# A change to a kernel

A Trainium2 kernel in raw Bass. Each change is traced through the code before it is run; then its result is given, and at the end why.

## The inputs

From the reference program:

~~~python
kernel_name = 'mk_seq_preln_d1_jaxref_r2_b5c8cb'
~~~

The reference program's inputs, by name, type and shape:

~~~text
L0_attn_x: float32 [4, 2048, 512]
L0_attn_conv_w: float32 [512, 1, 4]
L0_attn_conv_b: float32 [512]
L0_attn_Win: float32 [512, 80]
L0_attn_b_in: float32 [80]
L0_attn_Wout: float32 [16, 512]
L0_attn_b_out: float32 [512]
L0_attn_A_log: float32 [16]
L0_ffn_w_router: float32 [512, 64]
L0_ffn_b_router: float32 [64]
L0_ffn_we_gate: float32 [64, 512, 256]
L0_ffn_we_up: float32 [64, 512, 256]
L0_ffn_we_down: float32 [64, 256, 512]
L0_ffn_ws_gate: float32 [512, 256]
L0_ffn_ws_up: float32 [512, 256]
L0_ffn_ws_down: float32 [256, 512]
~~~

## The kernel

This version passes the check below. Parts that the changes do not touch are left out, as marked.

~~~python
from contextlib import ExitStack
import concourse.bass as bass
from concourse import mybir
ALU = mybir.AluOpType
ACT = mybir.ActivationFunctionType
AX = mybir.AxisListType
F32 = mybir.dt.float32
F32R = mybir.dt.float32r
BF16 = mybir.dt.bfloat16
I32 = mybir.dt.int32
U32 = mybir.dt.uint32
P = 128
B, L, D = 4, 2048, 512
T = B * L
DC = D // P
N_STATE, TAPS = 16, 4
PROJ = 3 * N_STATE
E, F, TOPK = 64, 256, 8
# ... lines 19 to 24 left out
ROW = D + E
# ... lines 26 to 28 left out
SUB = 4
# ... lines 30 to 42 left out
def constants(nc, k):
    with ExitStack() as ctx:
# ... lines 45 to 55 left out
        made = ctx.enter_context(nc.semaphore("consts_made"))
        cleared = ctx.enter_context(nc.semaphore("consts_cleared"))
        dve_made = ctx.enter_context(nc.semaphore("consts_dve_made"))
        R = B * N_STATE
        block = ctx.enter_context(nc.Block())
        @block.gpsimd
        def _(pool):
            nc.gpsimd.memset(k.bias_raw[:], 0.0).then_inc(cleared, 1)
# ... lines 64 to 82 left out
        def _(dve):
            nc.vector.memset(k.zeros[:], 0.0).then_inc(dve_made, 1)
            nc.vector.memset(k.wout_raw[:], 0.0).then_inc(dve_made, 1)
# ... lines 86 to 99 left out
            nc.vector.tensor_scalar(is_first[:], block_f[:], 0.0, float((SUB - 1) * L - P), ALU.is_equal, ALU.mult)
# ... lines 101 to 103 left out
            nc.vector.tensor_scalar(step[:], in_group[:], 0.0, float(P - SUB * L), ALU.is_equal, ALU.mult)
            dve.drain()
            nc.vector.scalar_tensor_tensor(out=step[:], in0=step[:], scalar=float(L), in1=is_first[:], op0=ALU.add,
# ... lines 107 to 110 left out
        def _(sp):
            sp.wait_ge(dve_made, 1)
            sp.dma_start(k.router_bias[:], k.b_router.partition_broadcast(P)).then_inc(k.wout_loaded, 16)
            sp.dma_start(k.rows[T:T + P, :], k.zeros[:]).then_inc(k.zeros_stored, 16)
            sp.dma_start(k.out[T:T + P, :], k.zeros[:, 0:D]).then_inc(k.zeros_stored, 16)
def ssm_inputs(nc, k):
    QT = 4
    QL = L // QT
    HB = 64
    with ExitStack() as ctx:
        def sb(name, shape, dt=F32):
            return ctx.enter_context(nc.sbuf_tensor(name, shape, dt))
        def ps(name, shape, dt=F32):
            return ctx.enter_context(nc.psum_tensor(name, shape, dt))
        def sem(name):
            return ctx.enter_context(nc.semaphore("a_" + name))
        x_in = sb("a_x", [P, 2, SUB, D])
# ... lines 128 to 132 left out
        xn = sb("a_xn", [P, SUB, D])
        xT_high = sb("a_xT_high", [P, DC, L + 2], F32R)
# ... lines 135 to 168 left out
        NT = L // P
        H = L // 2
        def keep_last(eng, half, late):
            at, to, first = HB * half, B * N_STATE * late + N_STATE * (B - 1), half + H * late
# ... lines 173 to 175 left out
        def _(sp):
            def load_wout():
                states = B * N_STATE
                for b in range(B):
                    for at in (0, states):
                        sp.dma_start(k.wout_raw[at + N_STATE * b:at + N_STATE * (b + 1), b, :], k.Wout) \
                            .then_inc(k.wout_loaded, 16)
                for at in (states, states + 32):
                    for b in range(B):
                        sp.dma_start(k.bias_raw[at:at + 1, b, :], k.b_out.unsqueeze(0)).then_inc(k.wout_loaded, 16)
# ... lines 186 to 193 left out
            def load_delta(half):
                rows = k.proj[half, 0].rearrange("b n l -> (b n) l")
                for late in range(2):
                    at = B * N_STATE * late
                    sp.dma_start(k.delta_parts[at:at + N_STATE * (B - 1), half, :],
                                 rows[0:N_STATE * (B - 1), H * late:H * late + H]).then_inc(k.delta_loaded, 16)
            peeled(sp, B, batch)
            sp.wait_ge(proj_stored, 96 * (B - 1))
            for half in range(2):
                load_delta(half)
            sp.wait_ge(proj_ready, QT * B - 1)
            for half in range(2):
                keep_last(sp, half, 0)
            sp.wait_ge(proj_ready, QT * B)
            sp.wait_ge(last_set, B)
# ... lines 209 to 211 left out
        def _(pool):
            with pool.Fori(0, B * QT // 2) as n:
# ... lines 214 to 217 left out
        def _(v):
            for x in (xT_high, xT_low):
                for at in (0, L + 1):
                    nc.vector.memset(x[:, :, at:at + 1].bitcast(F32), 0.0).then_inc(edges, 1)
            nc.vector.memset(proj[HB:P, L:L + 1], 0.0).then_inc(edges, 1)
# ... lines 223 to 236 left out
            def keep_low(b, q, s):
# ... lines 238 to 241 left out
                nc.vector.tensor_tensor(xT_low[:, :, at:at + P], turned[s][:], xT_high[:, :, at:at + P].bitcast(F32),
                                        ALU.subtract).then_inc(xT_low_ready, 1)
            def split_weights():
# ... lines 245 to 262 left out
                nc.vector.tensor_tensor(wtap_low[:], wtap[:], wtap_high[:].bitcast(F32), ALU.subtract)
                v.drain().then_inc(w_ready, 1)
            def batch(b):
                for q in range(QT):
                    next_b, next_q = (b, q + 1) if q + 1 < QT else (b + 1, 0)
                    begun = isinstance(b, int) and b == 0 and q == 0
                    more = (not isinstance(next_b, int) or next_b < B) and not begun
# ... lines 270 to 287 left out
            peeled(v, B, batch)
        @block.tensor
        def _(pe):
# ... lines 291 to 329 left out
            peeled(pe, B, batch)
            for part in range(4):
                project(B - 1, QT - 1, part)
        @block.scalar
        def _(act):
# ... lines 335 to 342 left out
            for j, w in enumerate((k.ws_gate, k.ws_up)):
# ... lines 344 to 354 left out
            def keep_high(b, q, s):
# ... lines 356 to 358 left out
                nc.scalar.copy(xT_high[:, :, at:at + P], turned[s][:]).then_inc(xT_high_ready, 1)
# ... lines 360 to 368 left out
            def store(b):
                act.drain()
                nc.scalar.copy(proj[0:PROJ, L - 1:L], b48[:]).then_inc(last_set, 1)
                act.wait_ge(last_set, b + 1)
                last = isinstance(b, int) and b == B - 1
                for j in range(1 if last else 0, 3):
                    for half in range(2):
                        at = HB * half + N_STATE * j
                        act.dma_start(k.proj[half, j, b], proj[at:at + N_STATE, half:L + half]) \
                            .then_inc(k.last_stored if last else proj_stored, 16)
            def batch(b):
                for q in range(QT):
                    last = isinstance(b, int) and b == B - 1 and q == QT - 1
# ... lines 382 to 395 left out
                    if isinstance(b, int) and b == 0 and q == 2:
                        act.wait_ge(k.shared_loaded, 16 * 4)
                        nc.scalar.copy(k.w_gu_high[:], k.w_gu[:])
                    if isinstance(b, int) and b == 0 and q == 3:
                        nc.scalar.copy(k.w_down_high[:], k.w_down[:])
            normalize(0, 0, 0)
            peeled(act, B, batch)
            keep_product(B - 1, QT - 2)
            keep_product(B - 1, QT - 1)
            store(B - 1)
def scan_states(nc, k):
    R = B * N_STATE
    H = L // 2
    with ExitStack() as ctx:
        def sb(name, shape, dt=F32):
            return ctx.enter_context(nc.sbuf_tensor("s_" + name, shape, dt))
        def sem(name):
            return ctx.enter_context(nc.semaphore("s_" + name))
        part = sb("part", [P, 2, 2, H])
        delta = sb("delta", [P, H])
        half_col = sb("half_col", [P, 1])
        minus_one = sb("minus_one", [P, 1])
        carry = sb("carry", [P, 1])
        a_log = sb("a_log", [P, 1])
        e_a = sb("e_a", [P, 1])
        is_big = sb("is_big", [P, 1])
        is_small = sb("is_small", [P, 1])
        a_safe = sb("a_safe", [P, 1])
        neg_e_a = sb("neg_e_a", [P, 1])
        scale_big = sb("scale_big", [P, 1])
        neg_small = sb("neg_small", [P, 1])
        sixth = sb("sixth", [P, 1])
        t0 = sb("t0", [P, H])
        t1 = sb("t1", [P, H])
        t2 = sb("t2", [P, H])
        t3 = sb("t3", [P, H])
        t4 = sb("t4", [P, H])
        a_loaded = sem("a_loaded")
        w_high_ready = sem("w_high_ready")
# ... lines 435 to 440 stand in the diff
        small_ready = sem("small_ready")
        delta_ready = sem("delta_ready")
        bc_ready = sem("bc_ready")
        act_step = sem("act_step")
        log_ready = sem("log_ready")
        softplus_ready = sem("softplus_ready")
        block = ctx.enter_context(nc.Block())
        bm, cm = (part[:, j, 0, :] for j in range(2))
        @block.sync
        def _(sp):
            for at in range(0, P, N_STATE):
                sp.dma_start(a_log[at:at + N_STATE, :], k.A_log.unsqueeze(1)).then_inc(a_loaded, 16)
            def load(j, half, sem):
                rows = k.proj[half, j].rearrange("b n l -> (b n) l")
                for late in range(2):
                    sp.dma_start(part[R * late:R * late + R, j - 1, half, :],
                                 rows[:, H * late:H * late + H]).then_inc(sem, 16)
            sp.wait_ge(k.last_stored, 16 * 4)
            for j in (1, 2):
                for half in range(2):
                    load(j, half, loaded_bc)
            sp.wait_ge(k.zeros_stored, 32)
        @block.gpsimd
# ... lines 464 to 477 stand in the diff
            pool.wait_ge(loaded_bc, 16 * 8)
            for x in range(2):
                nc.gpsimd.tensor_tensor(part[:, x, 0, :], part[:, x, 0, :], part[:, x, 1, :],
# ... lines 481 to 486 stand in the diff
            nc.scalar.activation(t1[:], t0[:], ACT.Sigmoid).then_inc(act_step, 1)
            act.drain()
# ... lines 489 to 497 stand in the diff
            nc.scalar.activation(t2[:], t0[:], ACT.Identity, scale=sixth[:], bias=half_col[:]).then_inc(affine_ready, 1)
            act.drain()
            nc.scalar.activation(t4[:], t1[:], ACT.Identity, scale=2.0, bias=minus_one[:]).then_inc(affine_ready, 1)
            act.wait_ge(product_ready, 1)
            nc.scalar.activation(t2[:], t2[:], ACT.Identity, scale=is_small[:], bias=is_small[:]).then_inc(affine_ready, 1)
            for late in range(2):
                act.wait_ge(states_made, late + 1)
                for copy in range(2):
                    nc.scalar.copy(k.states[0:R, copy, H * late:H * late + H],
# ... lines 507 to 512 stand in the diff
            v.drain()
            nc.vector.tensor_tensor(k.w_gu_low[:], k.w_gu[:], k.w_gu_high[:].bitcast(F32), ALU.subtract)
            nc.vector.tensor_tensor(k.w_down_low[:], k.w_down[:], k.w_down_high[:].bitcast(F32), ALU.subtract)
            v.wait_ge(exp_ready, 1)
            nc.vector.tensor_scalar(is_big[:], e_a[:], A_EPS, None, ALU.is_ge)
            nc.vector.tensor_scalar(is_small[:], e_a[:], A_EPS, None, ALU.is_lt)
            nc.vector.tensor_scalar(neg_e_a[:], e_a[:], -1.0, None, ALU.mult).then_inc(small_ready, 1)
            nc.vector.tensor_scalar(neg_small[:], e_a[:], A_EPS, -1.0, ALU.min, ALU.mult)
            v.drain()
            nc.vector.tensor_tensor(a_safe[:], e_a[:], is_small[:], ALU.max)
            nc.vector.tensor_scalar(sixth[:], neg_small[:], 1.0 / 6.0, None, ALU.mult).then_inc(small_ready, 1)
            v.drain()
            nc.vector.reciprocal(scale_big[:], a_safe[:])
            v.drain()
            nc.vector.tensor_scalar(scale_big[:], scale_big[:], is_big[:], -1.0, ALU.mult, ALU.mult)
            v.wait_ge(log_ready, 2)
            nc.vector.reciprocal(t4[:], t3[:])
            v.drain()
            nc.vector.scalar_tensor_tensor(out=t4[:], in0=t4[:], scalar=-1.0, in1=t1[:], op0=ALU.add, op1=ALU.mult)
            v.drain()
            nc.vector.scalar_tensor_tensor(out=t4[:], in0=t4[:], scalar=-1.0, in1=t2[:], op0=ALU.add, op1=ALU.add)
            v.drain()
            nc.vector.scalar_tensor_tensor(out=t0[:], in0=delta[:], scalar=0.0, in1=t4[:], op0=ALU.max,
                                           op1=ALU.subtract).then_inc(softplus_ready, 1)
            v.drain()
            v.wait_ge(act_step, 2)
            nc.vector.tensor_scalar(t3[:], t1[:], -1.0, 1.0, ALU.mult, ALU.add)
            v.drain()
            nc.vector.reciprocal(t3[:], t3[:])
            v.wait_ge(affine_ready, 1)
            nc.vector.scalar_tensor_tensor(out=t2[:], in0=t2[:], scalar=neg_small[:], in1=t0[:], op0=ALU.mult,
                                           op1=ALU.mult).then_inc(product_ready, 1)
            v.drain()
            v.wait_ge(affine_ready, 2)
            nc.vector.tensor_tensor(t1[:], t1[:], t3[:], ALU.mult)
            nc.vector.scalar_tensor_tensor(out=t4[:], in0=t4[:], scalar=scale_big[:], in1=t3[:], op0=ALU.mult,
                                           op1=ALU.mult)
# ... lines 550 to 556 left out
            nc.vector.tensor_tensor_scan(t2[0:R, :], t1[0:R, :], t4[0:R, :], 0.0, ALU.mult, ALU.add)
            v.drain()
            nc.vector.tensor_copy(carry[R:P, :], t2[0:R, H - 1:H])
            nc.vector.tensor_tensor(t3[0:R, :], cm[0:R], t2[0:R, :], ALU.mult).then_inc(states_made, 1)
            v.drain()
            nc.vector.tensor_tensor_scan(t2[R:P, :], t1[R:P, :], t4[R:P, :], carry[R:P, :], ALU.mult, ALU.add)
            v.drain()
            nc.vector.tensor_tensor(t0[0:R, :], cm[R:P], t2[R:P, :], ALU.mult).then_inc(states_made, 1)
            v.drain()
            for late in range(2):
                cols = slice(H * late, H * late + H)
                v.wait_ge(high_ready, 2 * late + 1)
                nc.vector.tensor_tensor(k.states[R:P, 0, cols], t3[0:R, :] if late == 0 else t0[0:R, :],
                                        k.states[0:R, 0, cols].bitcast(F32), ALU.subtract)
def token_tiles(nc, k):
    G = L // P
    with ExitStack() as ctx:
        def sb(name, shape, dt=F32):
            return ctx.enter_context(nc.sbuf_tensor("t_" + name, shape, dt))
        def ps(name, shape, dt=F32):
            return ctx.enter_context(nc.psum_tensor("t_" + name, shape, dt))
        def sem(name):
            return ctx.enter_context(nc.semaphore("t_" + name))
        x_in = sb("x_in", [P, SUB, D])
        chs = sb("chs", [P, 2, 2, P], F32R)
        x1 = sb("x1", [P, 2, SUB, D])
        stats = sb("stats", [P, SUB, 6])
        moments = sb("moments", [P, SUB, 2])
        var_eps = sb("var_eps", [P, SUB])
        rstd = sb("rstd", [P, SUB])
        shift = sb("shift", [P, SUB])
        xn = sb("xn", [P, 2, SUB, D])
        xT = sb("xT", [P, 2, DC, P])
        xT_high = sb("xT_high", [P, 2, DC, P], F32R)
        xT_low = sb("xT_low", [P, 2, DC, P], F32R)
        sig = sb("sig", [P, 2, F])
        silu = sb("silu", [P, 2, F])
# ... lines 594 to 600 stand in the diff
        lo4 = sb("lo4", [P, SUB, GROUPS, 4])
        hi2 = sb("hi2", [P, SUB, GROUPS, 2])
        mid2 = sb("mid2", [P, SUB, GROUPS, 2])
        lo2 = sb("lo2", [P, SUB, GROUPS, 2])
        hi1 = sb("hi1", [P, SUB, GROUPS])
        mid1 = sb("mid1", [P, SUB, GROUPS])
        lo1 = sb("lo1", [P, SUB, GROUPS])
        gscore = sb("gscore", [P, SUB, GROUPS])
        gsorted = sb("gsorted", [P, SUB, GROUPS])
        g_above = sb("g_above", [P, SUB, GROUPS])
        g_tied = sb("g_tied", [P, SUB, GROUPS])
        n_above = sb("n_above", [P, SUB])
        ones8 = sb("ones8", [P, GROUPS])
        g_rank = sb("g_rank", [P, SUB, GROUPS])
        g_open = sb("g_open", [P, SUB, GROUPS])
        masked = sb("masked", [P, SUB, E])
        top = sb("top", [P, SUB, TOPK])
        struck = sb("struck", [P, SUB, E])
        chosen = sb("chosen", [P, 2, SUB, E], BF16)
        picked = sb("picked", [P, SUB, E])
# ... lines 621 to 627 stand in the diff
        ps_r = ps("ps_r", [P, SUB, E])
        ps_h = ps("ps_h", [P, FC, P])
        ps_gu = [ps(f"ps_gu{i}", [P, 2, F]) for i in range(2)]
        ps_o = ps("ps_o", [P, D])
        ps_count = ps("ps_count", [E, SUB, P])
        first_y = (ps_y[:], ps_o[:], ps_gu[0][:].rearrange("p j f -> p (j f)"), ps_gu[1][:].rearrange("p j f -> p (j f)"))
        x_loaded = [sem(f"x_loaded{i}") for i in range(SUB)]
        chs_ready = sem("chs_ready")
        y_done = sem("y_done")
        x1_made = sem("x1_made")
        var_ready = sem("var_ready")
        rstd_ready = sem("rstd_ready")
        shift_ready = sem("shift_ready")
        normed = sem("normed")
        xn_stored = [sem(f"xn_stored{i}") for i in range(2)]
        xt_done = sem("xt_done")
        xT_ready = sem("xT_ready")
        xT_high_ready = sem("xT_high_ready")
        xT_low_ready = sem("xT_low_ready")
        r_done = sem("r_done")
        scored = sem("scored")
        gu_done = sem("gu_done")
        sig_ready = sem("sig_ready")
        h_made = sem("h_made")
        ht_done = sem("ht_done")
        hT_high_ready = sem("hT_high_ready")
# ... lines 654 to 663 stand in the diff
        ranks_loaded = sem("ranks_loaded")
        block = ctx.enter_context(nc.Block())
        rows = k.rows[0:T, :].rearrange("(b j p) d -> b j p d", j=G, p=P)
        out = k.out[0:T, :].rearrange("(b j p) d -> b j p d", j=G, p=P)
        def walk(eng, step):
            def pair(n, first, last):
                for half in range(2):
                    g = 2 * n + half
                    behind = half if first else 2
                    ahead = 1 - half if last else 2
                    for s in range(SUB):
                        step(g, half, s, behind, ahead)
            pair(0, True, False)
            pair(1, False, False)
            with eng.Fori(2, G // 2 - 1) as n:
                pair(n, False, False)
            pair(G // 2 - 1, False, True)
        @block.sync
        def _(sp):
            def load_x(g, s):
                sp.wait_ge(x1_made, SUB * g + s + 1)
                sp.dma_start(x_in[:, s, :], k.x_blocks[s, g]).then_inc(x_loaded[s], 16)
            def store_xn(g, half, s):
                sp.wait_ge(normed, SUB * g + s + 1)
                sp.dma_start(rows[s, g, :, 0:D], xn[:, half, s, :]).then_inc(xn_stored[half], 16)
            def store_weights(g):
                sp.wait_ge(weights_ready, g + 1)
                for s in range(SUB):
                    sp.dma_start(rows[s, g, :, D:ROW], weights[:, s, :]).then_inc(weights_stored, 16)
            def store_counts(g, half):
                sp.wait_ge(counts_kept, g + 1)
                sp.dma_start(k.counts[bass.ds(SUB * g, SUB)].rearrange("s e t -> e s t"), counts[:, half]) \
                    .then_inc(counts_stored[half], 16)
            def load_ranks(at, to):
                sp.dma_start(k.ranks[at:to, :, 0:P], k.counts[at:to]).then_inc(ranks_loaded, 16)
            def store_out(g, s):
                sp.wait_ge(out_made, SUB * g + s + 2)
                sp.dma_start(out[s, g], y_out[:, s, :]).then_inc(out_stored[s], 16)
            def step(g, half, s, behind, ahead):
                if ahead >= 2:
                    load_x(g + 2, s)
                if ahead >= 1 and s >= 2:
                    for t in (2 * s - 4, 2 * s - 3):
                        store_xn(g + 1, 1 - half, t)
                if s >= 2:
                    store_out(g, s - 2)
                elif behind >= 1:
                    store_out(g - 1, s + 2)
                if s == 0 and behind >= 2:
                    store_weights(g - 2)
                if s == 2 and behind >= 2:
                    store_counts(g - 2, half)
            for g in range(2):
                for s in range(SUB):
                    load_x(g, s)
# ... lines 719 to 741 stand in the diff
            def deviation(g):
                pool.wait_ge(var_ready, g + 1)
                after(pool, normed, SUB * g)
                nc.gpsimd.tensor_tensor(rstd[:], var_eps[:], k.nhalf[:], ALU.pow).then_inc(rstd_ready, 1)
            def weigh(g, half):
                pool.wait_ge(chosen_ready, g + 1)
                after(pool, weights_ready, g)
                nc.gpsimd.tensor_tensor(picked[:], scores[:, half], chosen[:, half], ALU.mult)
                pool.drain()
                nc.gpsimd.tensor_tensor(partial[:], picked[:, :, 0:E // 2], picked[:, :, E // 2:E], ALU.add)
                pool.drain()
                width = E // 4
                while width >= 1:
                    nc.gpsimd.tensor_tensor(partial[:, :, 0:width], partial[:, :, 0:width],
                                            partial[:, :, width:2 * width], ALU.add)
                    pool.drain()
                    width //= 2
                nc.gpsimd.tensor_scalar(total[:], partial[:, :, 0], 1e-20, 1.0 / ROUTED_SCALE, ALU.add, ALU.mult)
                pool.drain()
                nc.gpsimd.tensor_tensor(total[:], total[:], inverse[:], ALU.pow)
                pool.drain()
                after(pool, weights_stored, 16 * SUB * g)
                nc.gpsimd.tensor_tensor(weights[:], picked[:], total[:].unsqueeze(2).to_broadcast([P, SUB, E]),
                                        ALU.mult).then_inc(weights_ready, 1)
            def step(g, half, s, behind, ahead):
                if s == 1 and ahead >= 1:
                    deviation(g + 1)
                if s == SUB - 1 and behind >= 1:
                    weigh(g - 1, 1 - half)
            nc.gpsimd.memset(inverse[:], -1.0)
            pool.drain()
            deviation(0)
            walk(pool, step)
            weigh(G - 1, 1)
        @block.tensor
        def _(pe):
            pe.sem_inc(xt_done, 2 * SUB)
# ... lines 779 to 781 left out
            def ssm_out(g, half, s):
# ... lines 783 to 789 left out
                nc.tensor.matmul(bank[:], chs[:, half, 0, :], k.wout_high[:, s, :], start=True,
                                 stop=False)
                nc.tensor.matmul(bank[:], chs[:, half, 1, :], k.wout_low[:, s, :], start=False,
# ... lines 793 to 801 left out
            def gate_up(g, s, turned):
# ... lines 803 to 805 left out
                for j, (x, w) in enumerate(((xT_high, k.w_gu_high), (xT_high, k.w_gu_low), (xT_low, k.w_gu_high))):
# ... lines 807 to 822 left out
            def down(g, s):
# ... lines 824 to 826 left out
                for j, (x, w) in enumerate(((hT_high, k.w_down_high), (hT_high, k.w_down_low), (hT_low, k.w_down_high))):
# ... lines 828 to 887 left out
            turn_h(G - 1, SUB - 1)
            down(G - 1, SUB - 1)
            count(G - 1, 1)
        @block.scalar
        def _(act):
# ... lines 893 to 896 left out
            def copy_states(g, half):
                after(act, y_done, SUB * (g - 1))
                nc.scalar.copy(chs[:, half], k.states[:, :, bass.ds(P * g, P)].bitcast(F32)).then_inc(chs_ready, 1)
# ... lines 900 to 906 left out
            def keep_x(g, s):
# ... lines 908 to 910 left out
                nc.scalar.copy(xT[:, s % 2], ps_x[:]).then_inc(xT_ready, 1)
                nc.scalar.copy(xT_high[:, s % 2], ps_x[:]).then_inc(xT_high_ready, 1)
# ... lines 913 to 923 left out
            def keep_h(g, s):
# ... lines 925 to 927 left out
                nc.scalar.copy(hT_high[:, s % 2], ps_h[:]).then_inc(hT_high_ready, 1)
            def keep_counts(g, half):
                act.wait_ge(counted, g + 1)
                after(act, counts_stored[half], 8 * (g - half))
                nc.scalar.copy(counts[:, half], ps_count[:]).then_inc(counts_kept, 1)
# ... lines 933 to 962 left out
            keep_h(G - 1, SUB - 1)
            for half in range(2):
                keep_counts(G - 2 + half, half)
        @block.vector
        def _(v):
# ... lines 968 to 992 left out
            def keep_low(g, s):
# ... lines 994 to 996 left out
                nc.vector.tensor_tensor(xT_low[:, s % 2], ps_x[:], xT_high[:, s % 2].bitcast(F32),
                                        ALU.subtract).then_inc(xT_low_ready, 1)
            def keep_h_low(g, s):
# ... lines 1000 to 1002 left out
                nc.vector.tensor_tensor(hT_low[:, s % 2], ps_h[:], hT_high[:, s % 2].bitcast(F32),
                                        ALU.subtract).then_inc(hT_low_ready, 1)
# ... lines 1005 to 1012 left out
            def finish(g, half, s):
                i = SUB * g + s
                v.wait_ge(o_done, i + 3)
                after(v, out_stored[s], 16 * g)
                nc.vector.tensor_tensor(y_out[:, s, :], x1[:, half, s, :], ps_o[:], ALU.add).then_inc(out_made, 1)
# ... lines 1018 to 1120 left out
            keep_h_low(G - 1, SUB - 1)
            open_groups()
            finish(G - 1, 1, SUB - 2)
            choose(G - 1, 1)
            finish(G - 1, 1, SUB - 1)
def tile_table(nc, k):
    Q = TILES // P + 1
    with ExitStack() as ctx:
        def sb(name, shape, dt=F32):
            return ctx.enter_context(nc.sbuf_tensor("q_" + name, shape, dt))
# ... lines 1131 to 1136 left out
        this = sb("this", [P, Q])
        before = sb("before", [P, Q])
        expert = sb("expert", [P, Q])
        order = sb("order", [P, Q])
# ... lines 1141 to 1164 left out
        def ps(name, shape):
            return ctx.enter_context(nc.psum_tensor("q_" + name, shape, F32))
# ... lines 1167 to 1172 left out
        made = ctx.enter_context(nc.semaphore("q_made"))
        stored = ctx.enter_context(nc.semaphore("q_stored"))
        pairs_stored = ctx.enter_context(nc.semaphore("q_pairs_stored"))
        totalled = ctx.enter_context(nc.semaphore("q_totalled"))
        upto_made = ctx.enter_context(nc.semaphore("q_upto_made"))
        upto_turned = ctx.enter_context(nc.semaphore("q_upto_turned"))
        of_tile_made = ctx.enter_context(nc.semaphore("q_of_tile_made"))
        begins_made = ctx.enter_context(nc.semaphore("q_begins_made"))
        spread_out = ctx.enter_context(nc.semaphore("q_spread_out"))
        block = ctx.enter_context(nc.Block())
        @block.vector
        def _(v):
# ... lines 1185 to 1206 left out
            nc.vector.tensor_tensor(begins[:], ends[:], ps_turned[:, 1, 0:1], ALU.subtract)
# ... lines 1208 to 1218 left out
            for q in range(Q):
                for j, (tile, what, of) in enumerate(((this, expert, ones), (this, order, used),
# ... lines 1221 to 1223 left out
            nc.vector.tensor_tensor(order_of[:], order_of[:], used[:], ALU.subtract)
# ... lines 1225 to 1236 left out
            nc.vector.tensor_tensor(first[:], first[:], k.tile_f[:], ALU.subtract)
# ... lines 1238 to 1252 left out
            v.drain().then_inc(made, 1)
            for i, (at, to) in enumerate(((0, 512), (512, TABLE))):
                v.wait_ge(spread_out, 2 * i + 2)
                nc.vector.scalar_tensor_tensor(out=k.begin[:, at:to], in0=k.tile_row[0:NB, at:to], scalar=float(-P),
                                               in1=ps_begin[i][:, 0:to - at], op0=ALU.mult, op1=ALU.add)
                nc.vector.tensor_tensor(k.rank[:, at:to], k.rank_row[:, at:to], ps_first[i][:, 0:to - at], ALU.subtract)
            by_eight = pairs_row[:].rearrange("o (m s) f -> o m s f", s=UNROLL)
            by_four = pairs_row[:].rearrange("o (m s) f -> o m s f", s=SHORT)
            packed_eight = k.packed[:].rearrange("o (m s) -> o m s", s=UNROLL)
            packed_four = k.packed[:].rearrange("o (m s) -> o m s", s=SHORT)
            v.wait_ge(pairs_stored, 32)
            for t in range(UNROLL - 2, 0, -1):
                nc.vector.scalar_tensor_tensor(
                    out=places[:], in0=by_eight[:, :, UNROLL - 1, 0] if t == UNROLL - 2 else places[:],
                    scalar=float(WSLOTS), in1=by_eight[:, :, t, 0], op0=ALU.mult, op1=ALU.add)
                if t >= SHORT:
                    nc.vector.scalar_tensor_tensor(
                        out=experts[:], in0=by_four[:, :, SHORT - 1, 1] if t == UNROLL - 2 else experts[:],
                        scalar=float(E), in1=by_four[:, :, t - SHORT, 1], op0=ALU.mult, op1=ALU.add)
                v.drain()
            nc.vector.scalar_tensor_tensor(out=packed_eight[:, :, 0], in0=places[:], scalar=float(WSLOTS),
                                           in1=by_eight[:, :, 0, 0], op0=ALU.mult, op1=ALU.add)
            nc.vector.tensor_copy(packed_four[:, :, 1], experts[:])
        @block.tensor
        def _(pe):
            totals = k.ranks[:, :, P - 1]
            nc.tensor.matmul(ps_total[:], k.left[:], totals, start=True, stop=True).then_inc(totalled, 1)
            nc.tensor.matmul(ps_base[:], totals, k.ahead[:], start=True, stop=True).then_inc(totalled, 1)
            nc.tensor.matmul(ps_step[:], k.is_ahead[:], totals, start=True, stop=True).then_inc(totalled, 1)
            pe.wait_ge(upto_made, 1)
            nc.tensor.transpose(ps_turned[:, 0, :], upto[:], k.ident[:])
            nc.tensor.transpose(ps_turned[:, 1, :], tiles[:], k.ident[:]).then_inc(upto_turned, 1)
            pe.wait_ge(of_tile_made, 1)
            pe.wait_ge(begins_made, 2)
            for i, (at, to) in enumerate(((0, 512), (512, TABLE))):
                nc.tensor.matmul(ps_begin[i][:, 0:to - at], base[:], of_tile[:, at:to], start=True,
                                 stop=True).then_inc(spread_out, 1)
                nc.tensor.matmul(ps_first[i][:, 0:to - at], begins_row[:], of_tile[:, at:to], start=True,
# ... lines 1291 to 1296 stand in the diff
            sp.wait_ge(pairs_stored, 16)
            sp.dma_start(pairs_row[:], k.pairs.unsqueeze(0)).then_inc(pairs_stored, 16)
            sp.wait_ge(stored, 16)
            sp.dma_start(k.tiles[:], k.table.rearrange("t f -> (t f)").unsqueeze(0)).then_inc(stored, 16)
            sp.wait_ge(stored, 32)
def expert_tiles(nc, k):
    XS, YS = 8, 8
    AHEAD_FIND, AHEAD_IDS, AHEAD_X = 12, 7, 5
    AHEAD_W, WS = 6, 4
    RETIRE = 3
    with ExitStack() as ctx:
        def sb(name, shape, dt=F32):
            return ctx.enter_context(nc.sbuf_tensor("e_" + name, shape, dt))
        def ps(name, shape, dt=F32):
            return ctx.enter_context(nc.psum_tensor("e_" + name, shape, dt))
        def sem(name):
            return ctx.enter_context(nc.semaphore("e_" + name))
        W = 2 * DC * F + FC * D
        DOWN = 2 * DC * F
        w_raw = sb("w_raw", [P, 2, W])
        w_high = sb("w_high", [P, WSLOTS, W], F32R)
        w_low = sb("w_low", [P, WSLOTS, W], F32R)
        x_ids = sb("x_ids", [P, UNROLL], U32)
        y_ids = sb("y_ids", [P, UNROLL], U32)
        x = sb("x", [P, XS, ROW])
        weight = sb("weight", [P, UNROLL])
        xT_high = sb("xT_high", [P, 2, DC, P], F32R)
        xT_low = sb("xT_low", [P, 2, DC, P], F32R)
        silu = sb("silu", [P, 2, F])
        h = sb("h", [P, 2, F])
        hT_high = sb("hT_high", [P, 2, FC, P], F32R)
        hT_low = sb("hT_low", [P, 2, FC, P], F32R)
        y = sb("y", [P, YS, D])
        past = sb("past", [NB, SHORT, P], BF16)
        rest = sb("rest", [P, SHORT])
        below = sb("below", [P, 2, P])
        tokens = sb("tokens", [P, SHORT])
# ... lines 1334 to 1338 left out
        ps_y = [ps(f"ps_y{i}", [P, D]) for i in range(2)]
# ... lines 1340 to 1353 left out
        w_high_ready = [sem(f"w_high_ready{part}") for part in range(2)]
# ... lines 1355 to 1409 left out
        def _(sp):
            words = Words(sp)
            def load_weights(i, s):
# ... lines 1413 to 1415 left out
                after(sp, w_high_ready[0], i - WS + 1)
# ... lines 1417 to 1465 left out
        def _(pe):
# ... lines 1467 to 1475 left out
            def turn_x(i, s):
                pe.wait_ge(gathered[s % XS], 16 // XS * (i - s % XS) + 16)
                after(pe, xT_low_ready, i)
                chunks = x[:, s % XS, 0:D].rearrange("p (q c) -> p c q", c=DC)
# ... lines 1480 to 1485 left out
            def find(i, experts):
                pe.wait_ge(marked, i + SHORT)
                after(pe, picked, i)
                for t, e in enumerate(experts):
# ... lines 1490 to 1568 left out
        def _(act):
            words = Words(act)
            def split_high(i, s, part):
# ... lines 1572 to 1577 left out
                split_weights(act, words, s, lambda half, place: nc.scalar.copy(
                    w_high[:, bass.ds(place, 1), PARTS[part]], w_raw[:, bass.ds(half, 1), PARTS[part]]))
                act.drain().then_inc(w_high_ready[part], 1)
            def keep_x(i, s, slot):
# ... lines 1582 to 1584 left out
                nc.scalar.copy(xT_high[:, s % 2], ps_x[:]).then_inc(xT_high_ready, 1)
                after(act, retired, i - YS + 2)
                nc.scalar.copy(y_ids[:, bass.ds(slot, 1)], tile_ids[:, bass.ds(i, 1)])
                after(act, y_made, i - UNROLL + 1)
                nc.scalar.copy(weight[:, bass.ds(slot, 1)],
                               x[:, bass.ds(slot, 1), bass.ds(e + D, 1)].rearrange("p o d -> p (o d)")) \
# ... lines 1591 to 1595 left out
            def keep_h(i, s):
                act.wait_ge(ht_done, i + 1)
                after(act, y_done, i - 1)
                nc.scalar.copy(hT_high[:, s % 2], ps_h[:]).then_inc(hT_high_ready, 1)
            def take_ids(i, column):
                act.wait_ge(picked, i + 1)
                nc.scalar.copy(x_ids[:, bass.ds(column, 1)], tile_ids[:, bass.ds(i, 1)]).then_inc(ids_ready, 1)
# ... lines 1603 to 1627 left out
        def _(v):
            words = Words(v)
            def split_low(i, s, part):
                v.wait_ge(w_high_ready[part], i + 1)
                v.sem_inc(dve_begun, 1)
                split_weights(v, words, s, lambda half, place: nc.vector.tensor_tensor(
                    w_low[:, bass.ds(place, 1), PARTS[part]], w_raw[:, bass.ds(half, 1), PARTS[part]],
                    w_high[:, bass.ds(place, 1), PARTS[part]].bitcast(F32), ALU.subtract))
                v.drain().then_inc(w_low_ready[part], 1)
            def keep_low(i, s):
                v.wait_ge(xT_high_ready, i + 1)
                after(v, gu_done, i - 1)
                nc.vector.tensor_tensor(xT_low[:, s % 2], ps_x[:], xT_high[:, s % 2].bitcast(F32),
                                        ALU.subtract).then_inc(xT_low_ready, 1)
            def keep_h_low(i, s):
                v.wait_ge(hT_high_ready, i + 1)
                after(v, y_done, i - 1)
                nc.vector.tensor_tensor(hT_low[:, s % 2], ps_h[:], hT_high[:, s % 2].bitcast(F32),
                                        ALU.subtract).then_inc(hT_low_ready, 1)
# ... lines 1647 to 1661 left out
            def pick(i, t):
                v.wait_ge(found, i + t + 2)
                nc.vector.tensor_tensor(rest[:, t:t + 2], k.rank[:, bass.ds(i + t, 2)], ps_find[t // 2][:, :, P],
                                        ALU.subtract)
# ... lines 1666 to 1704 left out
def program(nc, x, conv_w, conv_b, Win, b_in, Wout, b_out, A_log, w_router, b_router,
            we_gate, we_up, we_down, ws_gate, ws_up, ws_down, out):
    with ExitStack() as ctx:
        def sb(name, shape, dt=F32):
            return ctx.enter_context(nc.sbuf_tensor(name, shape, dt))
# ... lines 1710 to 1727 left out
        k.proj = nc.dram_tensor("ssm_proj", [2, PROJ // N_STATE, B, N_STATE, L], F32).ap()
# ... lines 1729 to 1731 left out
        k.table = nc.dram_tensor("tile_table", [(TILES // P + 1) * P, 3], I32).ap()
# ... lines 1733 to 1739 left out
        k.packed = sb("packed", [1, TABLE], I32)
        with ExitStack() as early:
            def sb(name, shape, dt=F32):
                return early.enter_context(nc.sbuf_tensor(name, shape, dt))
            k.tri = sb("tri", [P, P], BF16)
            k.neg_tri = sb("neg_tri", [P, P], BF16)
            k.ahead = sb("ahead_bf", [NB, NB], BF16)
            k.is_ahead = sb("is_ahead", [NB, NB], BF16)
            k.left = sb("left", [NB, P], BF16)
            k.nhalf = sb("nhalf", [P, SUB])
            k.euler = sb("euler", [P, 1])
            k.tile_i = sb("tile_i", [P, TILES // P + 1], I32)
            k.tile_f = sb("tile_f", [P, TILES // P + 1])
            k.tile_row = sb("tile_row", [P, TABLE])
            k.rank_row = sb("rank_row", [P, TABLE])
            k.router_bias = sb("router_bias", [P, E])
            k.shared_rows = sb("shared_rows", [P, DC * (L + 2)], F32R)
            k.states = k.shared_rows[:, 0:2 * L].rearrange("p (c l) -> p c l", c=2)
            k.wout_high, k.wout_low = (k.shared_rows[:, at:at + B * D].rearrange("p (b d) -> p b d", b=B)
                                       for at in (2 * L, 2 * L + B * D))
            k.w_gu_high = sb("w_gu_high", [P, 2, DC, F], F32R)
            k.w_gu_low = sb("w_gu_low", [P, 2, DC, F], F32R)
            k.w_down_high = sb("w_down_high", [P, FC, D], F32R)
            k.w_down_low = sb("w_down_low", [P, FC, D], F32R)
            k.w_r = sb("w_r", [P, DC, E])
            k.wout_loaded = early.enter_context(nc.semaphore("wout_loaded"))
            k.shared_loaded = early.enter_context(nc.semaphore("shared_loaded"))
            k.delta_loaded = early.enter_context(nc.semaphore("delta_loaded"))
            k.last_stored = early.enter_context(nc.semaphore("last_stored"))
            k.delta_parts = k.w_gu_low[:].bitcast(F32).rearrange("p j c f -> p (j c f)").rearrange("p (h l) -> p h l", h=2)
            k.zeros_stored = early.enter_context(nc.semaphore("zeros_stored"))
            with ExitStack() as raw:
                k.zeros, k.wout_raw, k.bias_raw, k.w_gu, k.w_down = (
                    raw.enter_context(nc.sbuf_tensor(name, shape, F32)) for name, shape in
                    (("zeros", [P, ROW]), ("wout_raw", [P, B, D]), ("bias_raw", [P, B, D]),
                     ("w_gu", [P, 2, DC, F]), ("w_down", [P, FC, D])))
                k.proj_rows = raw.enter_context(nc.sbuf_tensor("proj_rows", [P, L + 1], F32))
# ... lines 1777 to 1782 stand in the diff
_INS = ["L0_attn_x", "L0_attn_conv_w", "L0_attn_conv_b", "L0_attn_Win", "L0_attn_b_in", "L0_attn_Wout", "L0_attn_b_out",
        "L0_attn_A_log", "L0_ffn_w_router", "L0_ffn_b_router", "L0_ffn_we_gate", "L0_ffn_we_up", "L0_ffn_we_down",
        "L0_ffn_ws_gate", "L0_ffn_ws_up", "L0_ffn_ws_down"]
def kernel(**inputs):
    import numpy as np
    import concourse.bacc as bacc
    from concourse.bass_utils import run_bass_kernel_spmd
    nc = bacc.Bacc("TRN2", target_bir_lowering=False, num_devices=1)
    arrays, args = {}, []
    for name in _INS:
        a = np.ascontiguousarray(inputs[name])
        arrays["in_" + name] = a
        args.append(nc.dram_tensor("in_" + name, a.shape, mybir.dt.from_np(a.dtype), kind="ExternalInput").ap())
    args.append(nc.dram_tensor("out_0", (T + P, D), F32, kind="ExternalOutput").ap())
    program(nc, *args)
    result = run_bass_kernel_spmd(nc, [arrays], core_ids=[0])
    return result.results[0]["out_0"][:T].reshape(B, L, D)
~~~

## The check

Each version is built for the chip and then run in the instruction-level simulator with its race detector on. The run must end, and the outputs must be finite and agree with the reference within bounds. A version can fail by a data race, a semaphore race, a deadlock, NaN or inf, wrong values, a read of memory that it has not written, or a refusal by the build. The simulator fills memory that was never written with NaN and refuses most reads of bytes that still belong to an earlier tile.

## Change 1, to the kernel above

~~~diff
--- before.py
+++ after.py
@@ -435,6 +435,7 @@
         states_made = sem("states_made")
         high_ready = sem("high_ready")
         affine_ready = sem("affine_ready")
+        bias_high_ready = sem("bias_high_ready")
         product_ready = sem("product_ready")
         loaded_bc = sem("loaded_bc")
         exp_ready = sem("exp_ready")
@@ -464,14 +465,16 @@
         def _(pool):
             nc.gpsimd.memset(half_col[:], 0.5)
             nc.gpsimd.memset(minus_one[:], -1.0)
+            pool.drain()
+            nc.gpsimd.memset(k.states[R:P, 1, :].bitcast(F32), 1.0)
+            pool.drain()
+            pool.wait_ge(w_high_ready, 1)
+            nc.gpsimd.tensor_tensor(k.wout_low[0:R], k.wout_raw[0:R], k.wout_high[0:R].bitcast(F32), ALU.subtract)
+            pool.drain()
             pool.wait_ge(a_loaded, P)
             nc.gpsimd.tensor_tensor(e_a[:], k.euler[:], a_log[:], ALU.pow).then_inc(exp_ready, 1)
             pool.drain()
-            nc.gpsimd.memset(k.states[R:P, 1, :].bitcast(F32), 1.0)
-            pool.drain()
-            pool.wait_ge(w_high_ready, 2)
-            nc.gpsimd.tensor_tensor(k.wout_low[0:R], k.wout_raw[0:R], k.wout_high[0:R].bitcast(F32), ALU.subtract)
-            pool.drain()
+            pool.wait_ge(bias_high_ready, 1)
             nc.gpsimd.tensor_tensor(k.wout_low[R + 32:P], k.bias_raw[R + 32:P], k.wout_low[R + 32:P].bitcast(F32),
                                     ALU.subtract)
             pool.drain()
@@ -481,6 +484,8 @@
                                         ALU.add).then_inc(bc_ready, 1)
         @block.scalar
         def _(act):
+            act.wait_ge(k.wout_loaded, 16 * (4 * B + 1))
+            nc.scalar.copy(k.wout_high[:], k.wout_raw[:]).then_inc(w_high_ready, 1)
             act.wait_ge(delta_ready, 1)
             nc.scalar.activation(t0[:], delta[:], ACT.Abs)
             act.drain()
@@ -489,9 +494,6 @@
             nc.scalar.activation(t2[:], t1[:], ACT.Ln).then_inc(log_ready, 1)
             act.drain()
             nc.scalar.activation(t3[:], t2[:], ACT.Sigmoid).then_inc(log_ready, 1)
-            act.wait_ge(k.wout_loaded, 16 * (4 * B + 1))
-            nc.scalar.copy(k.wout_high[:], k.wout_raw[:]).then_inc(w_high_ready, 1)
-            nc.scalar.copy(k.wout_low[R:P], k.bias_raw[R:P]).then_inc(w_high_ready, 1)
             act.wait_ge(softplus_ready, 1)
             act.wait_ge(small_ready, 2)
             nc.scalar.activation(t1[:], t0[:], ACT.Sigmoid, scale=neg_e_a[:]).then_inc(act_step, 1)
@@ -507,6 +509,8 @@
                                    t3[0:R, :] if late == 0 else t0[0:R, :]).then_inc(high_ready, 1)
         @block.vector
         def _(v):
+            v.wait_ge(k.wout_loaded, 16 * (4 * B + 1))
+            nc.vector.tensor_copy(k.wout_low[R:P], k.bias_raw[R:P]).then_inc(bias_high_ready, 1)
             v.wait_ge(k.delta_loaded, 16 * 8)
             nc.vector.tensor_tensor(delta[:], k.delta_parts[:, 0, :], k.delta_parts[:, 1, :], ALU.add) \
                 .then_inc(delta_ready, 1)
@@ -594,7 +598,7 @@
         h = sb("h", [P, 2, F])
         hT_high = sb("hT_high", [P, 2, FC, P], F32R)
         hT_low = sb("hT_low", [P, 2, FC, P], F32R)
-        y_out = sb("y_out", [P, SUB, D])
+        y_out = k.y_out
         scores = sb("scores", [P, 2, SUB, E])
         biased = sb("biased", [P, SUB, E])
         hi4 = sb("hi4", [P, SUB, GROUPS, 4])
@@ -621,7 +625,7 @@
         partial = sb("partial", [P, SUB, E // 2])
         total = sb("total", [P, SUB])
         inverse = sb("inverse", [P, SUB])
-        weights = sb("weights", [P, SUB, E])
+        weights = k.weights
         counts = sb("counts", [E, 2, SUB, P], BF16)
         ps_y = ps("ps_y", [P, D])
         ps_x = ps("ps_x", [P, DC, P])
@@ -654,10 +658,10 @@
         hT_low_ready = sem("hT_low_ready")
         o_done = sem("o_done")
         out_made = sem("out_made")
-        out_stored = [sem(f"out_stored{i}") for i in range(SUB)]
+        out_stored = k.out_stored
         chosen_ready = sem("chosen_ready")
         weights_ready = sem("weights_ready")
-        weights_stored = sem("weights_stored")
+        weights_stored = k.weights_stored
         counted = sem("counted")
         counts_kept = sem("counts_kept")
         counts_stored = [sem(f"counts_stored{i}") for i in range(2)]
@@ -719,23 +723,20 @@
             for s in range(SUB):
                 store_xn(0, 0, s)
             walk(sp, step)
-            for s in (SUB - 2, SUB - 1):
-                store_out(G - 1, s)
+            store_out(G - 1, SUB - 2)
+            store_weights(G - 2)
             for half in range(2):
                 sp.wait_ge(counts_stored[half], 16 * (G // 2 - 1))
             load_ranks(0, SUB * (G - 2))
-            for half, g in enumerate((G - 2, G - 1)):
-                store_counts(g, half)
+            store_counts(G - 2, 0)
+            store_out(G - 1, SUB - 1)
+            store_counts(G - 1, 1)
             for half in range(2):
                 sp.wait_ge(counts_stored[half], 16 * G // 2)
             load_ranks(SUB * (G - 2), NB)
-            for g in (G - 2, G - 1):
-                store_weights(g)
-            for s in range(SUB):
-                sp.wait_ge(out_stored[s], 16 * G)
+            store_weights(G - 1)
             for half in range(2):
                 sp.wait_ge(xn_stored[half], 16 * SUB * G // 2)
-            sp.wait_ge(weights_stored, 16 * SUB * G)
             sp.wait_ge(ranks_loaded, 32)
         @block.gpsimd
         def _(pool):
@@ -1291,6 +1292,9 @@
                                  stop=True).then_inc(spread_out, 1)
         @block.sync
         def _(sp):
+            for stored in k.out_stored:
+                sp.wait_ge(stored, 16 * (L // P))
+            sp.wait_ge(k.weights_stored, 16 * SUB * (L // P))
             sp.wait_ge(made, 1)
             sp.dma_start(k.pairs.rearrange("(q p) f -> p q f", p=P), pairs[:]).then_inc(pairs_stored, 16)
             sp.dma_start(k.table.rearrange("(q p) f -> p q f", p=P), table[:]).then_inc(stored, 16)
@@ -1777,6 +1781,10 @@
                 constants(nc, k)
                 ssm_inputs(nc, k)
                 scan_states(nc, k)
+            k.out_stored = [early.enter_context(nc.semaphore(f"out_stored{i}")) for i in range(SUB)]
+            k.weights_stored = early.enter_context(nc.semaphore("weights_stored"))
+            k.y_out = sb("y_out", [P, SUB, D])
+            k.weights = sb("weights", [P, SUB, E])
             token_tiles(nc, k)
             tile_table(nc, k)
         expert_tiles(nc, k)
~~~

### Trace

1. Hunks in order.
- Hunk 1 adds semaphore `bias_high_ready` in `scan_states`.
- Hunk 2 reorders gpsimd: the `k.states[R:P, 1]` memset and `wout_low[0:R]` come before the `e_a` pow. The first wait drops to `w_high_ready` 1 and `bias_high_ready` 1 is added.
- Hunks 3 and 4 move the `wout_high` copy to the head of the scalar queue and remove the scalar copy into `wout_low[R:P]`.
- Hunk 5 puts that copy first on vector.
- Hunks 6 to 8 alias `y_out`, `weights`, `out_stored` and `weights_stored` to objects held by `k`.
- Hunk 9 reorders the sync tail of `token_tiles` and drops the final waits on `out_stored` and `weights_stored`.
- Hunk 10 puts those waits at the head of the `tile_table` sync queue.
- Hunk 11 allocates the four `k` objects after the `raw` stack closes.

2. Is `wout_loaded` at 16*(4*B+1) = 272 the complete count? Increments: `router_bias` gives 1 DMA, `load_wout` gives 4*2 = 8, and the bias loop gives 2*4 = 8. That is 17 DMAs, 17*16 = 272. Scalar and vector each wait for the full sum, so no partial DMA can satisfy either wait. Both raw buffers were memset whole in the earlier `constants` block, so rows not loaded hold zeros. The reads of `wout_raw[:]` and `bias_raw[R:P]` are covered.

3. Who writes each part of `wout_high` and `wout_low`, with R = 64? Scalar writes `wout_high` on all partitions, then increments `w_high_ready` once. Gpsimd waits for 1, reads `wout_high[0:64]` and writes `wout_low[0:64]`. Vector writes `wout_low[64:128]` and increments `bias_high_ready`. Gpsimd waits for 1, then rewrites `wout_low[96:128]` as bias minus its rounded copy. Partitions 64 to 95 keep the rounded bias, as before. The two early writes lie on disjoint partitions. Only one increment exists for each wait value, and no printed line still asks for `w_high_ready` 2 in this phase. The name in `expert_tiles` is a separate list.

4. Is the vector copy legal? fp32 SBUF to float32r SBUF, starting at partition 64 on both sides, is plain `tensor_copy`. Rounding is done by the write dtype, and the low part is computed from what was actually written, so high plus low stays consistent whichever engine rounds. The next vector instruction reads `delta_parts`, which views `w_gu_low`; it does not touch `wout_low`. No neighbour needs a drain for it.

5. Could the earlier writes hit a live region of `shared_rows`? `states` covers columns 0 to 4095, `wout_high` 4096 to 6143 and `wout_low` 6144 to 8191, within 4*2050 = 8200. The 1.0 memset is on `states[64:128, 1]`. Scalar writes `states[0:64]`, and vector writes `states[64:128, 0]`. Disjoint. The previous user is in `ssm_inputs`, an earlier `Block`; scalar's last `keep_product` and `store` there follow the final projections. The delta DMAs in flight target `w_gu_low`, not this buffer. The proj stores in flight read the proj tile. Closed on the printed lines.

6. Do `half_col` and `minus_one` still reach scalar in order? Both memsets precede `pool.drain()`, then the pow increments `exp_ready`. Vector waits on it and increments `small_ready` twice; scalar waits `small_ready` 2 before the Identity activations. The chain holds. `a_loaded`: 8 DMAs give 128 = P.

7. Does the new order create a cycle in `scan_states`? Gpsimd needs scalar's first copy and vector's first copy before `bc_ready`, and both depend only on `wout_loaded`. The pow needs only `w_high_ready` and `a_loaded`. Scalar then waits `delta_ready`, which vector gives after its copy and `delta_loaded`. No cycle.

8. Tail of `token_tiles`, G = 16. Inside the walk the last trip g = 15 issues `store_out(14, 2)` at s = 0, `store_weights(13)` at s = 0, `store_out(14, 3)` at s = 1, `store_out(15, 0)` and `store_counts(13, 1)` at s = 2, and `store_out(15, 1)` at s = 3. The tail then needs out (15,2) and (15,3), weights 14 and 15, counts 14 and 15. All six appear exactly once in the new text.

9. Can `store_weights(14)` block? It waits `weights_ready` 15, from `weigh(14)` at gpsimd step g = 15, s = 3. `weigh(14)` wants `weights_stored` 64*14 = 896, met by stores 0 to 13, all issued by then. It also wants `chosen_ready` 15, which vector produces by the scheme `weigh(g - 1)` relies on. `weigh(15)` wants 64*15 = 960, met by the newly earlier `store_weights(14)`, so the single `weights` buffer is not overwritten under its DMA.

10. Can the counts waits block before `store_out(15, 3)`? The first waits are 16*7 = 112 per half; halves 0 and 1 have stores g = 0..12 and 1..13, seven each. `store_counts(14, 0)` waits `counts_kept` 15, from `keep_counts(14, 0)` on scalar after `keep_h(15, 3)`. Vector's last `finish` needs `out_stored[3]` at 240, given by `store_out(14, 3)`, already issued. Nothing printed waits for the completion of `store_out(15, 3)` in this block. `keep_counts(15, 1)` wants 8*14 = 112, met. The final waits are 16*16//2 = 128, eight stores per half. PE's `count` body is left out, but its last call precedes no sync dependence printed other than these. No cycle.

11. Dropping the waits leaves the last four `out` stores without a wait of their own and up to eight weight stores in flight at block end. Do their sources survive? `y_out` and `weights` come from `sb`, which at that point is the `early` version; `raw` uses `enter_context` directly and never rebinds `sb`. They stay allocated through `tile_table`, so no `q_` tensor lands on them. `counts`, `xn` and `k.ranks` DMAs are still waited for (128, 512 and 32).

12. Destinations and counts in `tile_table`: `out_stored[i]` waits 16*(2048//128) = 256 = sixteen stores. `weights_stored` waits 16*4*16 = 1024 = 64 stores of 16. Both are full sums. The Trainium skill's DMA page says only the full increment shows that data landed, and full totals are what is used. Readers of `k.rows` and `k.out` are in `expert_tiles`, after this block. The semaphores are released only at the `early` exit, after those waits.

13. Space: `token_tiles` keeps its total (8 KiB and 1 KiB merely move owner). `tile_table` now carries 9 KiB more, yet the token phase beside it held far larger tiles (`x1` and `xn` 16 KiB each, `x_in` 8 KiB) that are gone. Semaphores: five more in the table phase, few against the 256 on the core, of which some are reserved. Stack order holds, since `raw` has closed before the new entries. No printed name clashes with `y_out`, `weights` or `out_stored0`.

14. Weighing: the riskiest new access is the `y_out` and `weights` DMAs crossing a block boundary. It closes by the allocation in `early` and the waits of 256 and 1024 in `tile_table`. The second is vector's `wout_low[R:P]` against gpsimd's rewrite, closed by `pool.wait_ge(bias_high_ready, 1)`. No fault was found; the remaining doubt lies in left-out bodies. The forecast is a pass.

Verdict before the run: it passes the check (chance of passing: 90 in 100).

### Result

The version failed with a data race.

~~~text
RaceCondition: Single-core race (core 0)
READ(tile_table) without proper synchronization with prior op WRITE(tile_table) that updates out_stored3 to 272, but this READ only waited on out_stored3 >= 256. Both are SDMA packets (numbered per (queue, engine) ring, over the whole run, in the order their producers registered them): prior is packets on HWDGE queue of SP (qSPDynamicHW) engines 0,1,2,3,4,5,6,7,8,9,10,11,12,13,14,15 (#382 on engine 0); current is packets on HWDGE queue of SP (qSPDynamicHW) engines 0 (#384 on engine 0): the two DMAs spray these bytes over their engines differently (or the simulator does not know which engine mo [cut]
Prior Instruction I-6267 :  SP DMACopy out=[dt.int32@tile_table_set:[[3, 128], [384, 5], [1, 3]]] in=[dt.int32@q_table_set:[[15, 128], [3, 5], [1, 3]]] queue=qSPDynamicHW mode=Copy oob_is_err=True cce_op=AluOpType.bypass single_packet=False ant_dge_precooked=True  update:S[out_stored3]+=16
Current Instruction I-6271 :  SP DMACopy wait:S[out_stored3]>=16 out=[dt.int32@tiles_set:[[1920, 1], [1, 1920]]] in=[dt.int32@tile_table_set:[[1920, 1], [1, 1920]]] queue=qSPDynamicHW mode=Copy oob_is_err=True cce_op=AluOpType.bypass single_packet=False ant_dge_precooked=True  update:S[out_stored3]+=16
~~~

## Trying a fix

The message has I-6271 read `tile_table` while the write by I-6267 is unordered before it; its text is cut after the engine numbers. I-6267 raises `out_stored3` to 272, and I-6271 waits for 16 on `out_stored3`, although the code means `q_stored`. The added loop `for stored in k.out_stored:` makes `stored` a local of the sync function, which hides the outer `stored`. After the loop it names the fourth output semaphore, already at 16 * 16 = 256. So `sp.wait_ge(stored, 16)` and `sp.wait_ge(stored, 32)` pass at once, before the table has landed or `k.tiles` is written. Step 12 counted totals without this binding. A repair can make the increments and waits written with `stored` below the loop reach `q_stored`. Renaming the loop variable does so for every use. No other printed loop hides a semaphore that is used after it.

~~~diff
--- before.py
+++ after.py
@@ -1293,6 +1293,6 @@
         @block.sync
         def _(sp):
-            for stored in k.out_stored:
-                sp.wait_ge(stored, 16 * (L // P))
+            for out_sem in k.out_stored:
+                sp.wait_ge(out_sem, 16 * (L // P))
             sp.wait_ge(k.weights_stored, 16 * SUB * (L // P))
             sp.wait_ge(made, 1)
~~~

With the loop variable renamed, the table store increments `q_stored` from 0 to 16, its wait for 16 holds back the read, and the wait for 32 covers the store to `k.tiles`. The four output waits still reach 256 each. No count, tile or semaphore is added. What remains is a fault in `expert_tiles` that the race hid; the output and weight stores are fully awaited before it, so a pass is likely. Chance of passing: 93 in 100.

The patched version passed the check.

The run confirms that the renamed loop variable cures the fault: both waits on `stored` again count the completions of this function's own DMAs. The patch adds no order beyond what the code already asked for and gives up no overlap and no part of the change. Renaming the outer `stored` and every use of it would serve as well. The fault in `expert_tiles` that the forecast allowed for did not appear. The patched version was not run on a chip.

## Why change 1 failed

The rule is Python scoping: a name bound anywhere in a function is local to all of that function, unless it is declared `nonlocal` or `global`. Before the change, `def _(sp)` bound no `stored`, so its waits reached the enclosing semaphore. The Trainium skill's DMA page adds that sharing a queue does not order two DMAs; the first one's completion semaphore does. By that page a chip would be exposed to a stale or partial table; not run.

The trace in hindsight. Step 12 checked that "`out_stored[i]` waits 16*(2048//128) = 256" but did not ask what the loop variable's name does to the lines below it. Step 13 wrote "No printed name clashes with `y_out`, `weights` or `out_stored0`"; it compared tensor and semaphore names, not the new Python name. The binding above the block and the later waits in the same function were all printed, so step 14 was wrong to leave the remaining doubt to left-out bodies.

Step 11 also has a miscount that did not cause the failure. `weigh(15)` waits for `weights_stored` 960 before it increments `weights_ready`, and `store_weights(15)` waits for that increment, so at most four weight stores are in flight at block end, not eight.

To carry over. When a change binds a name inside a nested function, by a loop, an assignment or otherwise, check whether that name is already used there from the enclosing scope, and resolve every use of it in that function to the object it now denotes; for a semaphore, also to its current value. A use that runs before the new binding does not reach the outer object either: it raises an error.
